# A change to a kernel

A Trainium2 kernel in raw Bass. Each change is traced through the code before it is run; then its result is given, and at the end why.

## The inputs

The reference program's inputs, by name, type and shape:

~~~text
L0_attn_x: float32 [4, 256, 512]
L0_attn_Wq: float32 [512, 512]
L0_attn_Wk: float32 [128, 512]
L0_attn_Wv: float32 [128, 512]
L0_attn_Wo: float32 [512, 512]
L0_ffn_W1: float32 [512, 2048]
L0_ffn_fc1_bias: float32 [2048]
L0_ffn_W2: float32 [2048, 512]
L0_ffn_fc2_bias: float32 [512]
L1_attn_w_qkv: float32 [768, 512]
L1_attn_b_qkv: float32 [768]
L1_attn_w_dense: float32 [512, 512]
L1_attn_b_dense: float32 [512]
L1_ffn_w12: float32 [1024, 512]
L1_ffn_b12: float32 [1024]
L1_ffn_w3: float32 [512, 512]
L1_ffn_b3: float32 [512]
~~~

## The kernel

This version passes the check below. Parts that the changes do not touch are left out, as marked.

~~~python
from contextlib import ExitStack
import numpy as np
import concourse.bass as bass
from concourse import mybir
F32 = mybir.dt.float32
F32R = mybir.dt.float32r
BF16 = mybir.dt.bfloat16
ALU = mybir.AluOpType
ACT = mybir.ActivationFunctionType
AX = mybir.AxisListType
P = 128
B, T, D = 4, 256, 512
HD = 16
NH, NKV = 32, 8
REP = NH // NKV
KT = D // P
QKV = (NH + 2 * NKV) * HD
S = 4
UH = NH // S
TT = T // P
NT = B * TT
HALF = B * T // 2
HT = HALF // P
ROWS = 96
MROW = 4 * HD
EPS = 1e-5
SCALES = (1.0 / 4.0, 1.0 / 16.0)
MASKED = -1e38
CHUNKS = (2048 // P, 512 // P)
ACC = (0, 1, 2, 6)
RAW = 3
BESIDE = 9
HID = (5, 4, 3, 7)
def parts(x):
    count = KT * (x[1] + 1) if x[0] == "up" else 4
    return [("part", x, p) for p in range(count - 1)] + [x]
def woven(main, side, ahead=0):
    o, done = [], 0
    for k, x in enumerate(main):
        o.append(x)
        want = len(side) * max(k + 1 - ahead, 0) // (len(main) - ahead)
        o += side[done:want]
        done = want
    return o
def attention_start(L):
    n0, u0 = B * L, B * S * L
    first = L == 0
    o = [("ln", n0), ("xn", n0, 0), ("xn", n0, 1), ("store_xn", n0)]
    if first:
        o += [("split", L, "attn", 2), ("stats", L, 1), ("split", L, "attn", 0), ("rstd", L, 1)]
    o += [("ln", n0 + 1)]
    for pair in (2, 0):
        o += parts(("qkv", n0, pair)) + [("store", n0, pair)]
    o += [("load_km", n0, 0), ("load_q", n0, 0), ("load_q", n0, 1)]
    if first:
        o += [("split", L, "attn", 1), ("stats", L, 2), ("rstd", L, 2)]
    o += parts(("qkv", n0, 1)) + [("store", n0, 1), ("load_ke", n0, 0)]
    if first:
        o += [("load_q", n0, 2), ("load_q", n0, 3), ("load_km", n0, 1), ("load_ke", n0, 1)]
    o += [("xn", n0 + 1, 0), ("xn", n0 + 1, 1), ("store_xn", n0 + 1), ("v", n0)]
    if first:
        o += [("stats", L, 3), ("rstd", L, 3)]
    for pair, u in ((0, u0), (1, u0 + 1)):
        proj = parts(("qkv", n0 + 1, pair)) + [("store", n0 + 1, pair)]
        ms = [("m", u, i) for i in range(8)]
        o += woven(ms, proj) if first else proj + ms
        if pair == 0:
            o += [("split", L, "attn", 3)] if first else [("load_km", n0, 1), ("load_ke", n0, 1)]
    k = o.index(("m", u0 + 1, 2))
    o = o[:k] + [("mt", u0), ("mrow", u0)] + o[k:]
    return o + ([("split", L, "attn", 4)] if first else [("load_q", n0, 2), ("load_q", n0, 3)])
def beside_units(n, L):
    b = n - B * L
    more = b < B - 1
    at = {(s, i): [] for s in range(S) for i in range(8)}
    def place(s, i, steps):
        for k, x in enumerate(steps):
            place_at = (s + (i + k) // 8, (i + k) % 8)
            at[place_at].append(x)
        return place_at
    def project(s, i, pair):
        end = place(s, i, parts(("qkv", n + 1, pair)))
        at[end].append(("store", n + 1, pair))
    if b > 0:
        place(0, 2, [("v", n)])
    if more:
        project(0, 2, 2)
        if b > 0:
            place(0, 0, parts(("qkv", n + 1, 0))[2:])
            at[0, 1].append(("store", n + 1, 0))
            project(2, 2, 1)
    if b > 0:
        place(0, 6, parts(("wo", n - 1, 0)))
        place(1, 1, parts(("wo", n - 1, 1)))
    if b + 2 < B:
        if L == 1:
            at[1, 5].append(("stats", L, b + 2))
            at[2, 0].append(("rstd", L, b + 2))
        at[2, 6].append(("ln", n + 2))
        at[3, 1].append(("xn", n + 2, 0))
        at[3, 4] += [("xn", n + 2, 1), ("store_xn", n + 2)]
        place(3, 6, parts(("qkv", n + 2, 0))[:2])
    if not more:
        at[2, 3].append(("split", L, "up", 0))
        at[2, 5].append(("split", L, "up", 1))
        at[2, 7].append(("split", L, "down", 0))
        place(3, 0, parts(("up", L, 0)))
        if L == 0:
            place(3, 4, parts(("up", L, 1)))
    return at
def attention_order(L):
    n0, u0, u1 = B * L, B * S * L, B * S * (L + 1)
    o = []
    for u in range(u0, u1):
        n, s = divmod(u, S)
        b = n - n0
        more = b < B - 1
        if s == 0:
            beside = beside_units(n, L)
        for i in range(8):
            if i == 0:
                if s == 0 and b > 0:
                    o += [("load_ke", n, 1), ("load_q", n, 3)]
                if s > 1 and more:
                    o += [("load_q", n + 1, s - 1)]
                if s == 2 and more:
                    o += [("load_km", n + 1, 1), ("load_ke", n + 1, 0)]
                if s > 0 and not more:
                    o += [("load_xf", L, s - 1)]
            o += [("st", u, i)]
            if u + 2 < u1:
                o += [("m", u + 2, i)]
            if i == 1 and u > u0:
                o += [("pv", u - 1, 1)]
            if i == 2 and u + 1 < u1:
                o += [("mt", u + 1), ("mrow", u + 1)]
            if i == 7 and s == 0 and more:
                o += [("load_km", n + 1, 0)]
            if i == 0 and s == 1 and more:
                o += [("load_q", n + 1, 0)]
            if i in (2, 3, 4, 5) and u > u0:
                o += [("norm", u - 1, i - 2)]
            if i == 5:
                o += [("pv", u, 0)]
            o += beside[s, i]
    o += [("load_xf", L, 3), ("pv", u1 - 1, 1)]
    o += [("norm", u1 - 1, k) for k in range(4)]
    o += [("hidden", L, 0), ("wo", n0 + B - 1, 0), ("wo", n0 + B - 1, 1)]
    return o + ([("up", L, 1)] if L == 1 else [])
def ffn_order(L):
    C = CHUNKS[L]
    first = 2 * C - BESIDE
    cut = L == 0
    o, late = [], []
    for c in range(2 * C + 1):
        part = []
# ... lines 157 to 164 left out
        if c >= 1:
# ... lines 166 to 168 left out
            if (c - 1) % C == C - 1:
                h = (c - 1) // C
                part += [("add", L, h)]
                if L == 1:
                    part += [("out", h)]
                elif h == 0:
                    part += [(kind, 1, b) for b in range(2) for kind in ("stats", "rstd")]
        if c + 1 < 2 * C:
            part += [("split", L, "down", c + 1)]
        if L == 0 and c % 4 == 2 and c < 20:
            part += [("split", 1, "attn", c // 4)]
        if cut:
            late += part
# ... lines 182 to 188 left out
def program_order():
    o = [("stats", 0, 0), ("rstd", 0, 0)] + attention_start(0)
    for L in range(2):
        o += attention_order(L) + ffn_order(L)
    return o
def work_banks(order, wk):
    bank, before, last, taken = {}, {}, {}, set()
    beside, recent = False, [3, 4, 5, 7]
    for step in order:
# ... lines 198 to 207 left out
            bank[x], before[x] = k, last.get(k)
            last[k] = x
            taken.add(k)
        if step in wk:
            taken.remove(bank[step])
            recent.remove(bank[step])
            recent.append(bank[step])
    return bank, before
def numbered(order, *kinds):
    return {x: k for k, x in enumerate(x for x in order if x[0] in kinds)}
def build(nc, x_in, attn_w, up_w, down_w, up_b, qkv_b, out_b, rope, out):
    order = program_order()
    wk = numbered(order, "m", "mt", "xn", "qkv", "v", "wo")
    cp = numbered(order, "xn", "qkv")
    sp = numbered(order, "split")
    stg = numbered(order, "store")
    stt = numbered(order, "stats")
    lns = numbered(order, "ln")
    ups = numbered(order, "up")
    downs = numbered(order, "down")
    adds = numbered(order, "add")
    bank_of, before = work_banks(order, wk)
# ... lines 230 to 237 left out
    hips = {x: k for k, x in enumerate(x for x in order if x[0] == "qkv" and x[1] >= B)}
    qscr = nc.dram_tensor("q_parts", (2 * B, S, 2 * HD, UH * T), F32, kind="Internal").ap()
    kscr = nc.dram_tensor("k_parts", (2 * B, 4, HD, NKV * T), F32, kind="Internal").ap()
    xscr = nc.dram_tensor("xn_parts", (2, 2, P, 2 * KT, HALF), F32, kind="Internal").ap()
    with ExitStack() as ctx:
        def sb(name, shape, dt=F32):
            return ctx.enter_context(nc.sbuf_tensor(name, shape, dt))
        def sem(name):
            return ctx.enter_context(nc.semaphore(name))
        banks = ctx.enter_context(nc.psum_tensor("banks", [P, 8, 512], F32))
# ... lines 248 to 253 left out
        xn = sb("xn", [P, TT, D])
# ... lines 255 to 272 left out
        table = sb("table", [P, 2, T])
        bias_qkv = sb("bias_qkv", [P, QKV // P])
        bias_up = sb("bias_up", [P, 24])
        bias_out = sb("bias_out", [P, 2, D], F32R)
        ones = sb("ones", [P, P], F32R)
        ident = sb("ident", [P, P])
        identb = sb("identb", [P, P], BF16)
# ... lines 280 to 287 left out
        rstd = sb("rstd", [P, NT])
# ... lines 289 to 291 left out
        bias_raw = probs[:, 0:2, :]
        hid_f = hid[:, 0]
        gate_f = hid[:, 1]
        x_loaded = [sem(f"x_loaded{b}") for b in range(B)]
        c_loaded = sem("c_loaded")
        made = sem("made")
        identb_made = sem("identb_made")
        bias_split = sem("bias_split")
        raw_loaded = [sem(f"raw_loaded{k}") for k in range(RAW)]
# ... lines 301 to 308 left out
        wk_emptied = sem("wk_emptied")
# ... lines 310 to 334 left out
        lo_done = sem("lo_done")
        bias_added = sem("bias_added")
        down_done = sem("down_done")
        added = sem("added")
        out_done = sem("out_done")
        def st_index(u, i):
            return 8 * u + i
        def unit(u):
            n, s = divmod(u, S)
            return n, s, s // 2
        def stores_in(layers, slot):
            return sum(k % 2 == slot for x, k in stg.items() if x[1] < B * layers)
        def work_bank(x):
            return bank_of[x]
        def last_fill(x, b):
            return [y for y in order[:order.index(x)] if bank_of.get(y) == b][-1]
        def stat_tiles(x):
            return range(TT * x[2], TT * x[2] + TT)
        def piece(L, what, k):
            if what == "attn":
                if k < 3:
                    to = [w_qkv[:, h, k, :, :] for h in range(2)]
                else:
                    to = [w_out[:, h, 2 * (k - 3):2 * (k - 3) + 2, :] for h in range(2)]
                return attn_w[L][:, k * 1024:(k + 1) * 1024], 1024, [y.rearrange("p k n -> p (k n)") for y in to]
            c = k % CHUNKS[L]
            if what == "up":
                n = 512 * (L + 1)
                return up_w[L][c], n, [w_up[:, k % 2, h, 0:n] for h in range(2)]
            return down_w[L][c], 512, [w_down[:, k % 2, h, :] for h in range(2)]
        def wait_weights_free(eng, L, what, k):
            if what == "attn" and L == 1:
                eng.wait_ge(wk_filled, wk[("wo", B - 1, 1)] + 1)
            if what == "up" and L == 1 and k < 2:
                eng.wait_ge(down_done, 2 * CHUNKS[0])
            if what == "up" and ups[("up", L, k)] >= 2:
                eng.wait_ge(up_done, ups[("up", L, k)] - 1)
            if what == "down" and downs[("down", L, k)] >= 2:
                eng.wait_ge(down_done, downs[("down", L, k)] - 1)
        IDENT, ZEROED, ONES_V, M_ROWS, ALL_MADE = 2, 3, 5, 6, 13
        block = ctx.enter_context(nc.Block())
        @block.sync
        def _(sp_):
            for b in range(B):
                if b == 2:
                    sp_.wait_ge(raw_loaded[2], 16)
                sp_.dma_start(x_res[:, TT * b:TT * b + TT, :],
                              x_in[b].rearrange("(t p) d -> p t d", p=P)).then_inc(x_loaded[b], 16)
            for dst, src in ((table[:, :, :], rope), (bias_qkv[:, :], qkv_b), (bias_up[:, :], up_b)):
                sp_.dma_start(dst, src).then_inc(c_loaded, 16)
            sp_.wait_ge(made, ZEROED)
            for row in (0, 32):
                sp_.dma_start(bias_raw[row:row + 2, :, :], out_b).then_inc(c_loaded, 16)
            for x in order:
                if x[0] == "store_xn":
                    n = x[1]
                    L, b = divmod(n, B)
                    sp_.wait_ge(wk_emptied, wk[("xn", n, 1)] + 1)
                    if n >= 1:
                        sp_.wait_ge(xn_stored, 16 * n)
                    sp_.dma_start(xscr[L, b // 2, :, :, (b % 2) * T:(b % 2) * T + T],
                                  xnT[:, :, :, :].rearrange("p h k t -> p (h k) t").bitcast(F32)).then_inc(xn_stored, 16)
                if x[0] == "store":
                    _, n, pair = x
                    k = stg[x]
                    if n < B:
                        sp_.wait_ge(wk_emptied, wk[("qkv", n, pair)] + 1)
                    else:
                        sp_.wait_ge(rot_lo, hips[("qkv", n, pair)] + 1)
                    if pair < 2:
                        for j in range(2):
                            dst = qscr[n, 2 * pair + j].rearrange("(h d) (g t) -> (d g) h t", h=2, g=UH)
                            sp_.dma_start(dst, stage[:, k % 2, :, j, :].bitcast(F32)).then_inc(staged[k % 2], 16)
                    else:
                        for j in range(2):
# ... lines 410 to 422 left out
                if x[0] in ("load_km", "load_ke"):
# ... lines 424 to 430 left out
                    elif n:
                        sp_.wait_ge(st_filled, st_index(S * (n - 1) + 2 * f + 1, 7) + 1)
                    sp_.dma_start(buf[0:4 * HD, 4 * f:4 * f + 4, :].rearrange("p g t -> p (g t)").bitcast(F32),
                                  kscr[n].rearrange("q d x -> (q d) x")[:, g]).then_inc(done, 16)
                if x[0] == "mrow":
                    u = x[1]
                    n, s, f = unit(u)
                    sp_.wait_ge(wk_emptied, wk[("mt", u)] + 1)
                    sp_.dma_start(big[MROW:MROW + 1, s, :, :].bitcast(F32),
                                  max_t[:, u % 2, :].bitcast(F32)).then_inc(m_loaded[s], 16)
                if x[0] == "load_xf":
                    _, L, e = x
                    h, part = divmod(e, 2)
                    sp_.wait_ge(xn_stored, 16 * B * (L + 1))
                    sp_.wait_ge(st_filled, st_index(S * (B * L + B - 1) + e, 7) + 1)
                    for rows in (slice(0, 64), slice(64, P)):
                        sp_.dma_start(big[rows, e, :, :].rearrange("p g t -> p (g t)").bitcast(F32),
# ... lines 448 to 458 left out
        def _(pool):
            def load(k, x):
                src, n, _ = piece(*x[1:])
                pool.dma_start(raw[:, k % RAW, 0:n], src).then_inc(raw_loaded[k % RAW], 16)
# ... lines 463 to 495 left out
            def in_order():
                pool.wait_ge(*last[0])
            for x in order:
# ... lines 499 to 509 left out
                if x[0] == "qkv" and x[1] >= B:
# ... lines 511 to 514 left out
                    if hips[x]:
                        pool.wait_ge(rot_done, hips[x])
                    in_order()
                    nc.gpsimd.tensor_tensor(rot_a[:, 0:w, :], qkv_v[:, 0:w, :],
                                            table[:, 0:1, :].to_broadcast([P, w, T]), ALU.mult).then_inc(rot_cos, 1)
                    last[0] = (rot_cos, hips[x] + 1)
                    pool.wait_ge(rot_hi, hips[x] + 1)
                    in_order()
                    nc.gpsimd.tensor_tensor(stage[:, k % 2, 1, 0:w, :], rot_b[:, 0:w, :],
                                            stage[:, k % 2, 0, 0:w, :].bitcast(F32), ALU.subtract).then_inc(rot_lo, 1)
                    last[0] = (rot_lo, hips[x] + 1)
        @block.tensor
        def _(pe):
            def work(x):
                k, y = bank_of[x], before[x]
                if y:
                    pe.wait_ge(wk_emptied, wk[y] + 1)
                if k == 7 and (not y or units_done[x] > units_done[y]):
                    pe.wait_ge(o_turned, units_done[x])
                if k in (4, 5) and y and hidden_done[x] > hidden_done[y]:
                    pe.wait_ge(lo_done, hidden_done[x])
                return k
            def three(out_ap, lhs, rhs, first, last, **kw):
                for j, (a, b_) in enumerate(((0, 0), (1, 0), (0, 1))):
                    mm = nc.tensor.matmul(out_ap, lhs(a), rhs(b_), start=first and j == 0, stop=last and j == 2, **kw)
                return mm
            pe.wait_ge(made, IDENT)
            for step in order:
# ... lines 543 to 547 left out
                def mine(groups):
                    w = len(groups) // count
                    return groups if part is None else groups[part * w:part * w + w]
                if x[0] == "xn":
# ... lines 552 to 554 left out
                    for c in range(KT):
                        mm = nc.tensor.transpose(banks[:, k, c * P:c * P + P], xn[:, t, c * P:c * P + P], ident[:, :])
                    mm.then_inc(wk_filled, 1)
                if x[0] == "qkv":
                    _, n, pair = x
                    k = work(x) if opens else work_bank(x)
                    if opens:
                        pe.wait_ge(wk_emptied, wk[("xn", n, 1)] + 1)
                        pe.wait_ge(lo_split, sp[("split", n // B, "attn", pair)] + 1)
                    for j, c in mine([(j, c) for j in range(2) for c in range(KT)]):
                        mm = three(banks[:, k, j * T:j * T + T],
                                   lambda h: w_qkv[:, h, pair, c, j * P:j * P + P], lambda h: xnT[:, h, c, :],
                                   c == 0, c == KT - 1)
                    if closes:
                        mm.then_inc(wk_filled, 1)
                if x[0] == "v":
                    n = x[1]
# ... lines 572 to 576 left out
                if x[0] == "m":
# ... lines 578 to 592 left out
                    if n >= B:
                        diagonal = banks[:, k, :].rearrange("p (r t) -> p r t", r=2)[:, :, t * P:t * P + P]
                        mm = nc.tensor.matmul(diagonal, identb[:, :], mask_qk[:, None, :].to_broadcast([P, 2, P]),
                                              start=False, stop=True, skip_group_check=True)
                    mm.then_inc(wk_filled, 1)
                if x[0] == "mt":
                    u = x[1]
                    n, s, f = unit(u)
                    k = work(x)
                    pe.wait_ge(wk_emptied, wk[("m", u, 7)] + 1)
                    for t in range(TT):
                        mm = nc.tensor.transpose(banks[0:UH, k, t * P:t * P + P], neg_max[:, s, t, :], ident[:, :])
                    mm.then_inc(wk_filled, 1)
                if x[0] == "st":
                    _, u, i = x
# ... lines 608 to 612 left out
                    if k == 0:
                        pe.wait_ge(made, ALL_MADE)
                    if x == ("st", B * S, 0):
                        pe.wait_ge(added, NT)
                    if i == 0:
                        pe.wait_ge(m_loaded[s], 16 * (n + 1))
                        pe.wait_ge(ke_loaded[f], 16 * (n + 1))
# ... lines 620 to 631 left out
                if x[0] == "pv":
# ... lines 633 to 637 left out
                    if x == ("pv", B * S, 0):
                        pe.wait_ge(added, NT)
                    if x == ("pv", B * S + 1, 0):
                        pe.wait_ge(wk_emptied, wk[last_fill(x, 7)] + 1)
                    if t == 0 and s == 0:
                        pe.wait_ge(wk_emptied, wk[("v", n)] + 1)
                    for g in range(4):
                        o = banks[32 * g:32 * g + 32, 6 + u % 2, :]
                        p_ = probs[:, 4 * t + g, :]
# ... lines 647 to 663 left out
                if x[0] == "up":
# ... lines 665 to 667 left out
                    if opens:
                        pe.wait_ge(lo_split, sp[("split", L, "up", c)] + 1)
                        if c % CHUNKS[L] == 0:
                            pe.wait_ge(xf_loaded[h], 64 * (L + 1))
                        if c < 2:
                            for k in hid_banks:
                                pe.wait_ge(wk_emptied, wk[last_fill(x, k)] + 1)
                            if 7 in hid_banks:
                                pe.wait_ge(o_turned, B * S * (L + 1))
                        else:
# ... lines 678 to 684 left out
                    if closes:
                        mm.then_inc(up_done, 1)
                if x[0] == "bias":
                    _, L, h = x
                    if h == 0:
                        pe.wait_ge(exp_done, 8 * B * S * (L + 1))
                        pe.wait_ge(o_turned, B * S * (L + 1))
                    else:
                        pe.wait_ge(added, 4 * (2 * L + h))
                    pe.wait_ge(bias_split, 1)
                    for t in range(HT):
                        nc.tensor.matmul(banks[:, ACC[t], :], ones[:, :], bias_out[:, L, :],
                                         start=True, stop=False, skip_group_check=True)
                if x[0] == "down":
                    _, L, c = x
                    if opens:
                        pe.wait_ge(lo_split, sp[("split", L, "down", c)] + 1)
                        pe.wait_ge(lo_done, downs[x] + 1)
                    for t in mine(range(HT)):
                        mm = three(banks[:, ACC[t], :], lambda h: hid_part[L][h][:, c % 2, t * P:t * P + P],
                                   lambda h: w_down[:, c % 2, h, :], False, c % CHUNKS[L] == CHUNKS[L] - 1,
                                   skip_group_check=True)
                    if closes:
                        mm.then_inc(down_done, 1)
        @block.scalar
        def _(act):
            copies = 0
            for x in order:
# ... lines 713 to 732 left out
                if x[0] == "qkv":
# ... lines 734 to 738 left out
                    if n < B:
                        if k >= 2:
                            act.wait_ge(staged[k % 2], 32 * (k // 2))
                        ins = nc.scalar.copy(stage[:, k % 2, 0, 0:w, :], bank[:, 0:w, :])
                    else:
                        if hips[x]:
                            act.wait_ge(rot_cos, hips[x])
                            act.wait_ge(wk_emptied, wk[next(y for y, k_ in hips.items() if k_ == hips[x] - 1)] + 1)
                        for j in range(w):
                            ins = nc.scalar.activation(qkv_v[:, j, :], bank[:, j, :], ACT.Identity,
                                                       bias=bias_qkv[:, 2 * pair + j:2 * pair + j + 1])
                    if pair == 2:
                        if n % B:
                            act.wait_ge(wk_filled, wk[("v", n - 1)] + 1)
                        elif n:
                            act.wait_ge(wk_filled, wk[("v", n - 1)] + 1)
                        if n < B:
                            ins = nc.scalar.copy(v_t[:, :], bank[:, 1, :])
                        else:
                            ins = nc.scalar.activation(v_t[:, :], bank[:, 1, :], ACT.Identity, bias=bias_qkv[:, 5:6])
                    ins.then_inc(wk_copied, 1)
                    if n >= B:
                        act.wait_ge(rot_done, hips[x] + 1)
                        act.wait_ge(staged[k % 2], 32 * (k // 2))
                        nc.scalar.copy(stage[:, k % 2, 0, 0:w, :], rot_b[:, 0:w, :]).then_inc(rot_hi, 1)
                if x[0] == "st":
# ... lines 765 to 785 left out
                if x[0] == "hidden":
                    _, L, c = x
                    k = ups[("up", L, c)]
                    hid_hi = hid_part[L][0]
                    act.wait_ge(up_done, k + 1)
                    act.wait_ge(c_loaded, 80)
                    cc = c % CHUNKS[L]
                    if c == 0:
                        act.wait_ge(pv_done, 2 * B * S * (L + 1) - 1)
                    if c == 0 and L == 1:
                        for e in range(2):
                            act.wait_ge(staged[e], 32 * stores_in(L + 1, e))
                    if L == 0:
                        bias = bias_up[:, cc:cc + 1]
# ... lines 800 to 814 left out
        def _(dve):
            steps = [0]
            def link(ins):
                steps[0] += 1
                ins.then_inc(stat_steps, 1)
                dve.wait_ge(stat_steps, steps[0])
            for x in order:
# ... lines 822 to 841 left out
                if x[0] == "rstd":
# ... lines 843 to 848 left out
                    link(nc.vector.tensor_tensor(rs1[:, t], rs1[:, t], var_e[:, t], ALU.mult))
                    link(nc.vector.tensor_scalar(rs1[:, t], rs1[:, t], -0.5, 1.5, ALU.mult, ALU.add))
                    link(nc.vector.tensor_tensor(rstd[:, t], rs0[:, t], rs1[:, t], ALU.mult))
                    if x == ("rstd", 0, B - 1):
                        nc.vector.tensor_copy(identb[:, :], ident[:, :]).then_inc(identb_made, 1)
                        dve.wait_ge(c_loaded, 80)
                        link(nc.vector.tensor_copy(bias_out[:, :, :], bias_raw[:, :, :]))
                        nc.vector.tensor_tensor(bias_out[32:64, :, :], bias_raw[32:64, :, :],
                                                bias_out[32:64, :, :].bitcast(F32), ALU.subtract).then_inc(bias_split, 1)
                if x[0] == "ln":
                    n = x[1]
                    for t in range(TT):
                        tile = TT * (n % B) + t
                        if n:
                            dve.wait_ge(wk_filled, wk[("xn", n - 1, t)] + 1)
                        nc.vector.tensor_scalar(xn[:, t, :], x_res[:, tile, :], mv[:, tile, 0:1], rstd[:, tile:tile + 1],
                                                ALU.subtract, ALU.mult).then_inc(ln_done, 1)
                if x[0] == "xn":
                    _, n, t = x
                    dve.wait_ge(wk_copied, cp[x] + 1)
                    nc.vector.tensor_tensor(xnT[:, 1, :, t * P:t * P + P],
                                            banks[:, work_bank(x), :].rearrange("p (k t) -> p k t", k=KT),
                                            xnT[:, 0, :, t * P:t * P + P].bitcast(F32), ALU.subtract).then_inc(wk_emptied, 1)
                if x[0] == "qkv":
                    _, n, pair = x
                    k = stg[("store", n, pair)]
                    w = 2 if pair < 2 else 1
                    dve.wait_ge(wk_copied, cp[x] + 1)
                    if n < B:
                        bank = banks[:, work_bank(x), :].rearrange("p (j t) -> p j t", j=2)
                        nc.vector.tensor_tensor(stage[:, k % 2, 1, 0:w, :], bank[:, 0:w, :],
                                                stage[:, k % 2, 0, 0:w, :].bitcast(F32), ALU.subtract).then_inc(wk_emptied, 1)
                    else:
                        if hips[x]:
                            dve.wait_ge(rot_lo, hips[x])
                        other = table[:, 1:2, :]
                        nc.vector.tensor_tensor(rot_b[0:64, 0:w, :], qkv_v[64:P, 0:w, :],
                                                other[64:P].to_broadcast([64, w, T]), ALU.mult).then_inc(rot_sin, 1)
                        nc.vector.tensor_tensor(rot_b[64:P, 0:w, :], qkv_v[0:64, 0:w, :],
                                                other[0:64].to_broadcast([64, w, T]), ALU.mult).then_inc(wk_emptied, 1)
                        dve.wait_ge(rot_sin, hips[x] + 1)
                        dve.wait_ge(wk_emptied, wk[x] + 1)
                        dve.wait_ge(rot_cos, hips[x] + 1)
                        nc.vector.tensor_tensor(rot_b[:, 0:w, :], rot_b[:, 0:w, :], rot_a[:, 0:w, :],
                                                ALU.add).then_inc(rot_done, 1)
                if x[0] == "v":
                    n = x[1]
                    dve.wait_ge(wk_filled, wk[x] + 1)
                    if n == 0:
                        dve.wait_ge(made, ONES_V)
                    if n:
                        dve.wait_ge(pv_done, 2 * S * n)
                    nc.vector.tensor_copy(v_sb[:, :, :, 0:HD],
                                          banks[:, work_bank(x), 0:TT * P].rearrange("p (t g d) -> p t g d", t=TT, g=NKV)
                                          ).then_inc(wk_emptied, 1)
                if x[0] == "m":
                    _, u, i = x
# ... lines 906 to 950 left out
                if x[0] == "hidden":
# ... lines 952 to 962 left out
                    if k >= 2:
                        dve.wait_ge(down_done, k - 1)
                    nc.vector.tensor_tensor(hid_lo[:, c % 2, :], hid_f[:, c % 2, :], hid_hi[:, c % 2, :].bitcast(F32),
                                            ALU.subtract).then_inc(lo_done, 1)
                if x[0] == "add":
                    _, L, h = x
                    dve.wait_ge(down_done, downs[("down", L, (h + 1) * CHUNKS[L] - 1)] + 1)
                    for t in range(HT):
                        nc.vector.tensor_tensor(x_res[:, HT * h + t, :], x_res[:, HT * h + t, :], banks[:, ACC[t], :],
                                                ALU.add).then_inc(added, 1)
_PERM_HEAD = [[4 * (4 * (s // 2) + g) + 2 * (s % 2) + r for g in range(4) for r in range(2)] for s in range(S)]
def _layouts(i):
    def q_rows(head_row):
        return np.array([head_row(_PERM_HEAD[s][h]) + d for s in range(S) for d in range(HD) for h in range(UH)])
    def kd(base):
        return np.array([base(g) + d for d in range(HD) for g in range(NKV)])
    def gd(base):
        return np.array([base(g) + d for g in range(NKV) for d in range(HD)])
    def by_part(w):
        return w.T.reshape(KT, P, -1).transpose(1, 0, 2)
# ... lines 983 to 990 left out
    attn = [np.concatenate([by_part(w).reshape(P, KT, 3, 2 * P).transpose(0, 2, 1, 3).reshape(P, -1),
                            o.reshape(P, -1)], 1) for w, o in zip((w0, w1), outs)]
# ... lines 993 to 996 left out
    up_b = np.concatenate([i["L0_ffn_fc1_bias"].reshape(-1, P), i["L1_ffn_b12"].reshape(-1, P)]).T
    zero = np.zeros(D, np.float32)
    out_b = np.stack([np.stack([i["L0_ffn_fc2_bias"], i["L1_ffn_b3"]]), np.stack([zero, i["L1_attn_b_dense"]])])
# ... lines 1000 to 1002 left out
    row = np.arange(P) // 8
    rope = np.stack([cos[row % 8], np.where((row < 8)[:, None], sin[row % 8], -sin[row % 8])], 1).astype(np.float32)
# ... lines 1005 to 1008 left out
def kernel(**inputs):
    import concourse.bacc as _bacc
    from concourse.bass_utils import run_bass_kernel_spmd as _run
    nc = _bacc.Bacc("TRN2", target_bir_lowering=False, num_devices=1)
    arrays = _layouts({k: np.asarray(v) for k, v in inputs.items()})
    a = {k: nc.dram_tensor(f"in_{k}", v.shape, F32, kind="ExternalInput").ap() for k, v in arrays.items()}
    out = nc.dram_tensor("out", (B, T, D), F32, kind="ExternalOutput").ap()
    build(nc, a["x"], [a["attn0"], a["attn1"]], [a["up0"], a["up1"]], [a["down0"], a["down1"]],
          a["up_b"], a["qkv_b"], a["out_b"], a["rope"], out)
    r = _run(nc, [{f"in_{k}": v for k, v in arrays.items()}], core_ids=[0])
    return r.results[0]["out"]
~~~

## The check

Each version is built for the chip and then run in the instruction-level simulator with its race detector on. The run must end, and the outputs must be finite and agree with the reference within bounds. A version can fail by a data race, a semaphore race, a deadlock, NaN or inf, wrong values, a read of memory that it has not written, or a refusal by the build. The simulator fills memory that was never written with NaN and refuses most reads of bytes that still belong to an earlier tile.

## Change 1, to the kernel above

~~~diff
--- before.py
+++ after.py
@@ -34,6 +34,11 @@
 def parts(x):
     count = KT * (x[1] + 1) if x[0] == "up" else 4
     return [("part", x, p) for p in range(count - 1)] + [x]
+def project(n, pair):
+    x = ("qkv", n, pair)
+    return parts(x) + [("drain", x)] + ([("round", x)] if n >= B else []) + [("store", n, pair)]
+def transposed(n):
+    return [("xn", n, 0), ("xn", n, 1), ("drain", ("xn", n, 0)), ("drain", ("xn", n, 1)), ("store_xn", n)]
 def woven(main, side, ahead=0):
     o, done = [], 0
     for k, x in enumerate(main):
@@ -45,23 +50,21 @@
 def attention_start(L):
     n0, u0 = B * L, B * S * L
     first = L == 0
-    o = [("ln", n0), ("xn", n0, 0), ("xn", n0, 1), ("store_xn", n0)]
+    o = [("ln", n0)] + transposed(n0)
     if first:
         o += [("split", L, "attn", 2), ("stats", L, 1), ("split", L, "attn", 0), ("rstd", L, 1)]
     o += [("ln", n0 + 1)]
     for pair in (2, 0):
-        o += parts(("qkv", n0, pair)) + [("store", n0, pair)]
+        o += project(n0, pair)
     o += [("load_km", n0, 0), ("load_q", n0, 0), ("load_q", n0, 1)]
     if first:
-        o += [("split", L, "attn", 1), ("stats", L, 2), ("rstd", L, 2)]
-    o += parts(("qkv", n0, 1)) + [("store", n0, 1), ("load_ke", n0, 0)]
+        o += [("split", L, "attn", 1)]
+    o += project(n0, 1) + [("load_ke", n0, 0)]
     if first:
         o += [("load_q", n0, 2), ("load_q", n0, 3), ("load_km", n0, 1), ("load_ke", n0, 1)]
-    o += [("xn", n0 + 1, 0), ("xn", n0 + 1, 1), ("store_xn", n0 + 1), ("v", n0)]
-    if first:
-        o += [("stats", L, 3), ("rstd", L, 3)]
+    o += transposed(n0 + 1) + [("v", n0)]
     for pair, u in ((0, u0), (1, u0 + 1)):
-        proj = parts(("qkv", n0 + 1, pair)) + [("store", n0 + 1, pair)]
+        proj = project(n0 + 1, pair)
         ms = [("m", u, i) for i in range(8)]
         o += woven(ms, proj) if first else proj + ms
         if pair == 0:
@@ -78,35 +81,27 @@
             place_at = (s + (i + k) // 8, (i + k) % 8)
             at[place_at].append(x)
         return place_at
-    def project(s, i, pair):
-        end = place(s, i, parts(("qkv", n + 1, pair)))
-        at[end].append(("store", n + 1, pair))
     if b > 0:
-        place(0, 2, [("v", n)])
+        place(0, 3, [("v", n)])
     if more:
-        project(0, 2, 2)
+        place(0, 2, project(n + 1, 2))
         if b > 0:
-            place(0, 0, parts(("qkv", n + 1, 0))[2:])
-            at[0, 1].append(("store", n + 1, 0))
-            project(2, 2, 1)
+            place(0, 0, project(n + 1, 0)[2:])
+            place(2, 1, project(n + 1, 1))
     if b > 0:
         place(0, 6, parts(("wo", n - 1, 0)))
         place(1, 1, parts(("wo", n - 1, 1)))
     if b + 2 < B:
-        if L == 1:
-            at[1, 5].append(("stats", L, b + 2))
-            at[2, 0].append(("rstd", L, b + 2))
+        at[1, 5].append(("stats", L, b + 2))
+        at[2, 0].append(("rstd", L, b + 2))
         at[2, 6].append(("ln", n + 2))
-        at[3, 1].append(("xn", n + 2, 0))
-        at[3, 4] += [("xn", n + 2, 1), ("store_xn", n + 2)]
+        place(3, 1, transposed(n + 2))
         place(3, 6, parts(("qkv", n + 2, 0))[:2])
     if not more:
         at[2, 3].append(("split", L, "up", 0))
         at[2, 5].append(("split", L, "up", 1))
         at[2, 7].append(("split", L, "down", 0))
-        place(3, 0, parts(("up", L, 0)))
-        if L == 0:
-            place(3, 4, parts(("up", L, 1)))
+        place(3, 0, parts(("up", L, 0))[:4])
     return at
 def attention_order(L):
     n0, u0, u1 = B * L, B * S * L, B * S * (L + 1)
@@ -134,7 +129,7 @@
                 o += [("pv", u - 1, 1)]
             if i == 2 and u + 1 < u1:
                 o += [("mt", u + 1), ("mrow", u + 1)]
-            if i == 7 and s == 0 and more:
+            if i == 1 and s == 1 and more:
                 o += [("load_km", n + 1, 0)]
             if i == 0 and s == 1 and more:
                 o += [("load_q", n + 1, 0)]
@@ -143,7 +138,10 @@
             if i == 5:
                 o += [("pv", u, 0)]
             o += beside[s, i]
-    o += [("load_xf", L, 3), ("pv", u1 - 1, 1)]
+    rest = parts(("up", L, 0))[4:] if L == 1 else parts(("up", L, 1))
+    if L == 0:
+        o += rest[:1]
+    o += [("load_xf", L, 3), ("pv", u1 - 1, 1)] + rest[1 - L:]
     o += [("norm", u1 - 1, k) for k in range(4)]
     o += [("hidden", L, 0), ("wo", n0 + B - 1, 0), ("wo", n0 + B - 1, 1)]
     return o + ([("up", L, 1)] if L == 1 else [])
@@ -171,10 +169,10 @@
                 part += [("add", L, h)]
                 if L == 1:
                     part += [("out", h)]
-                elif h == 0:
-                    part += [(kind, 1, b) for b in range(2) for kind in ("stats", "rstd")]
         if c + 1 < 2 * C:
             part += [("split", L, "down", c + 1)]
+        if L == 0 and C < c < C + 5:
+            part += [(("stats", "rstd")[(c - C - 1) % 2], 1, (c - C - 1) // 2)]
         if L == 0 and c % 4 == 2 and c < 20:
             part += [("split", 1, "attn", c // 4)]
         if cut:
@@ -208,16 +206,19 @@
             bank[x], before[x] = k, last.get(k)
             last[k] = x
             taken.add(k)
-        if step in wk:
-            taken.remove(bank[step])
-            recent.remove(bank[step])
-            recent.append(bank[step])
+        if step[0] == "drain" or step in wk and step[0] not in ("xn", "qkv"):
+            x = step[1] if step[0] == "drain" else step
+            taken.remove(bank[x])
+            recent.remove(bank[x])
+            recent.append(bank[x])
     return bank, before
 def numbered(order, *kinds):
     return {x: k for k, x in enumerate(x for x in order if x[0] in kinds)}
 def build(nc, x_in, attn_w, up_w, down_w, up_b, qkv_b, out_b, rope, out):
     order = program_order()
     wk = numbered(order, "m", "mt", "xn", "qkv", "v", "wo")
+    em = {x: k for k, x in enumerate(x[1] if x[0] == "drain" else x for x in order
+                                     if x[0] in ("m", "mt", "v", "wo", "drain"))}
     cp = numbered(order, "xn", "qkv")
     sp = numbered(order, "split")
     stg = numbered(order, "store")
@@ -293,6 +294,7 @@
         hid_f = hid[:, 0]
         gate_f = hid[:, 1]
         x_loaded = [sem(f"x_loaded{b}") for b in range(B)]
+        bias_loaded = sem("bias_loaded")
         c_loaded = sem("c_loaded")
         made = sem("made")
         identb_made = sem("identb_made")
@@ -335,6 +337,7 @@
         lo_done = sem("lo_done")
         bias_added = sem("bias_added")
         down_done = sem("down_done")
+        acc_filled = sem("acc_filled")
         added = sem("added")
         out_done = sem("out_done")
         def st_index(u, i):
@@ -375,30 +378,33 @@
         block = ctx.enter_context(nc.Block())
         @block.sync
         def _(sp_):
-            for b in range(B):
-                if b == 2:
-                    sp_.wait_ge(raw_loaded[2], 16)
+            def load_x(b):
                 sp_.dma_start(x_res[:, TT * b:TT * b + TT, :],
                               x_in[b].rearrange("(t p) d -> p t d", p=P)).then_inc(x_loaded[b], 16)
-            for dst, src in ((table[:, :, :], rope), (bias_qkv[:, :], qkv_b), (bias_up[:, :], up_b)):
-                sp_.dma_start(dst, src).then_inc(c_loaded, 16)
+            load_x(0)
+            load_x(1)
             sp_.wait_ge(made, ZEROED)
             for row in (0, 32):
-                sp_.dma_start(bias_raw[row:row + 2, :, :], out_b).then_inc(c_loaded, 16)
+                sp_.dma_start(bias_raw[row:row + 2, :, :], out_b).then_inc(bias_loaded, 16)
             for x in order:
                 if x[0] == "store_xn":
                     n = x[1]
                     L, b = divmod(n, B)
-                    sp_.wait_ge(wk_emptied, wk[("xn", n, 1)] + 1)
+                    sp_.wait_ge(wk_emptied, em[("xn", n, 1)] + 1)
                     if n >= 1:
                         sp_.wait_ge(xn_stored, 16 * n)
                     sp_.dma_start(xscr[L, b // 2, :, :, (b % 2) * T:(b % 2) * T + T],
                                   xnT[:, :, :, :].rearrange("p h k t -> p (h k) t").bitcast(F32)).then_inc(xn_stored, 16)
+                    if n == 1:
+                        load_x(2)
+                        load_x(3)
+                        for dst, src in ((table[:, :, :], rope), (bias_qkv[:, :], qkv_b), (bias_up[:, :], up_b)):
+                            sp_.dma_start(dst, src).then_inc(c_loaded, 16)
                 if x[0] == "store":
                     _, n, pair = x
                     k = stg[x]
                     if n < B:
-                        sp_.wait_ge(wk_emptied, wk[("qkv", n, pair)] + 1)
+                        sp_.wait_ge(wk_emptied, em[("qkv", n, pair)] + 1)
                     else:
                         sp_.wait_ge(rot_lo, hips[("qkv", n, pair)] + 1)
                     if pair < 2:
@@ -435,7 +441,7 @@
                 if x[0] == "mrow":
                     u = x[1]
                     n, s, f = unit(u)
-                    sp_.wait_ge(wk_emptied, wk[("mt", u)] + 1)
+                    sp_.wait_ge(wk_emptied, em[("mt", u)] + 1)
                     sp_.dma_start(big[MROW:MROW + 1, s, :, :].bitcast(F32),
                                   max_t[:, u % 2, :].bitcast(F32)).then_inc(m_loaded[s], 16)
                 if x[0] == "load_xf":
@@ -518,6 +524,11 @@
                     nc.gpsimd.tensor_tensor(rot_a[:, 0:w, :], qkv_v[:, 0:w, :],
                                             table[:, 0:1, :].to_broadcast([P, w, T]), ALU.mult).then_inc(rot_cos, 1)
                     last[0] = (rot_cos, hips[x] + 1)
+                if x[0] == "round":
+                    x = x[1]
+                    _, n, pair = x
+                    w = 2 if pair < 2 else 1
+                    k = stg[("store", n, pair)]
                     pool.wait_ge(rot_hi, hips[x] + 1)
                     in_order()
                     nc.gpsimd.tensor_tensor(stage[:, k % 2, 1, 0:w, :], rot_b[:, 0:w, :],
@@ -528,7 +539,7 @@
             def work(x):
                 k, y = bank_of[x], before[x]
                 if y:
-                    pe.wait_ge(wk_emptied, wk[y] + 1)
+                    pe.wait_ge(wk_emptied, em[y] + 1)
                 if k == 7 and (not y or units_done[x] > units_done[y]):
                     pe.wait_ge(o_turned, units_done[x])
                 if k in (4, 5) and y and hidden_done[x] > hidden_done[y]:
@@ -559,7 +570,7 @@
                     _, n, pair = x
                     k = work(x) if opens else work_bank(x)
                     if opens:
-                        pe.wait_ge(wk_emptied, wk[("xn", n, 1)] + 1)
+                        pe.wait_ge(wk_emptied, em[("xn", n, 1)] + 1)
                         pe.wait_ge(lo_split, sp[("split", n // B, "attn", pair)] + 1)
                     for j, c in mine([(j, c) for j in range(2) for c in range(KT)]):
                         mm = three(banks[:, k, j * T:j * T + T],
@@ -599,7 +610,7 @@
                     u = x[1]
                     n, s, f = unit(u)
                     k = work(x)
-                    pe.wait_ge(wk_emptied, wk[("m", u, 7)] + 1)
+                    pe.wait_ge(wk_emptied, em[("m", u, 7)] + 1)
                     for t in range(TT):
                         mm = nc.tensor.transpose(banks[0:UH, k, t * P:t * P + P], neg_max[:, s, t, :], ident[:, :])
                     mm.then_inc(wk_filled, 1)
@@ -613,7 +624,7 @@
                     if k == 0:
                         pe.wait_ge(made, ALL_MADE)
                     if x == ("st", B * S, 0):
-                        pe.wait_ge(added, NT)
+                        pe.wait_ge(added, NT - 1)
                     if i == 0:
                         pe.wait_ge(m_loaded[s], 16 * (n + 1))
                         pe.wait_ge(ke_loaded[f], 16 * (n + 1))
@@ -638,9 +649,9 @@
                     if x == ("pv", B * S, 0):
                         pe.wait_ge(added, NT)
                     if x == ("pv", B * S + 1, 0):
-                        pe.wait_ge(wk_emptied, wk[last_fill(x, 7)] + 1)
+                        pe.wait_ge(wk_emptied, em[last_fill(x, 7)] + 1)
                     if t == 0 and s == 0:
-                        pe.wait_ge(wk_emptied, wk[("v", n)] + 1)
+                        pe.wait_ge(wk_emptied, em[("v", n)] + 1)
                     for g in range(4):
                         o = banks[32 * g:32 * g + 32, 6 + u % 2, :]
                         p_ = probs[:, 4 * t + g, :]
@@ -671,7 +682,7 @@
                             pe.wait_ge(xf_loaded[h], 64 * (L + 1))
                         if c < 2:
                             for k in hid_banks:
-                                pe.wait_ge(wk_emptied, wk[last_fill(x, k)] + 1)
+                                pe.wait_ge(wk_emptied, em[last_fill(x, k)] + 1)
                             if 7 in hid_banks:
                                 pe.wait_ge(o_turned, B * S * (L + 1))
                         else:
@@ -689,10 +700,10 @@
                     if h == 0:
                         pe.wait_ge(exp_done, 8 * B * S * (L + 1))
                         pe.wait_ge(o_turned, B * S * (L + 1))
-                    else:
-                        pe.wait_ge(added, 4 * (2 * L + h))
                     pe.wait_ge(bias_split, 1)
                     for t in range(HT):
+                        if h == 1:
+                            pe.wait_ge(added, HT * 2 * L + t + 1)
                         nc.tensor.matmul(banks[:, ACC[t], :], ones[:, :], bias_out[:, L, :],
                                          start=True, stop=False, skip_group_check=True)
                 if x[0] == "down":
@@ -704,6 +715,8 @@
                         mm = three(banks[:, ACC[t], :], lambda h: hid_part[L][h][:, c % 2, t * P:t * P + P],
                                    lambda h: w_down[:, c % 2, h, :], False, c % CHUNKS[L] == CHUNKS[L] - 1,
                                    skip_group_check=True)
+                        if c % CHUNKS[L] == CHUNKS[L] - 1 and t < HT - 1:
+                            mm.then_inc(acc_filled, 1)
                     if closes:
                         mm.then_inc(down_done, 1)
         @block.scalar
@@ -743,7 +756,7 @@
                     else:
                         if hips[x]:
                             act.wait_ge(rot_cos, hips[x])
-                            act.wait_ge(wk_emptied, wk[next(y for y, k_ in hips.items() if k_ == hips[x] - 1)] + 1)
+                            act.wait_ge(wk_emptied, em[next(y for y, k_ in hips.items() if k_ == hips[x] - 1)] + 1)
                         for j in range(w):
                             ins = nc.scalar.activation(qkv_v[:, j, :], bank[:, j, :], ACT.Identity,
                                                        bias=bias_qkv[:, 2 * pair + j:2 * pair + j + 1])
@@ -757,7 +770,11 @@
                         else:
                             ins = nc.scalar.activation(v_t[:, :], bank[:, 1, :], ACT.Identity, bias=bias_qkv[:, 5:6])
                     ins.then_inc(wk_copied, 1)
-                    if n >= B:
+                if x[0] == "round":
+                        x = x[1]
+                        _, n, pair = x
+                        k = stg[("store", n, pair)]
+                        w = 2 if pair < 2 else 1
                         act.wait_ge(rot_done, hips[x] + 1)
                         act.wait_ge(staged[k % 2], 32 * (k // 2))
                         nc.scalar.copy(stage[:, k % 2, 0, 0:w, :], rot_b[:, 0:w, :]).then_inc(rot_hi, 1)
@@ -788,7 +805,7 @@
                     k = ups[("up", L, c)]
                     hid_hi = hid_part[L][0]
                     act.wait_ge(up_done, k + 1)
-                    act.wait_ge(c_loaded, 80)
+                    act.wait_ge(c_loaded, 48)
                     cc = c % CHUNKS[L]
                     if c == 0:
                         act.wait_ge(pv_done, 2 * B * S * (L + 1) - 1)
@@ -849,12 +866,6 @@
                     link(nc.vector.tensor_tensor(rs1[:, t], rs1[:, t], var_e[:, t], ALU.mult))
                     link(nc.vector.tensor_scalar(rs1[:, t], rs1[:, t], -0.5, 1.5, ALU.mult, ALU.add))
                     link(nc.vector.tensor_tensor(rstd[:, t], rs0[:, t], rs1[:, t], ALU.mult))
-                    if x == ("rstd", 0, B - 1):
-                        nc.vector.tensor_copy(identb[:, :], ident[:, :]).then_inc(identb_made, 1)
-                        dve.wait_ge(c_loaded, 80)
-                        link(nc.vector.tensor_copy(bias_out[:, :, :], bias_raw[:, :, :]))
-                        nc.vector.tensor_tensor(bias_out[32:64, :, :], bias_raw[32:64, :, :],
-                                                bias_out[32:64, :, :].bitcast(F32), ALU.subtract).then_inc(bias_split, 1)
                 if x[0] == "ln":
                     n = x[1]
                     for t in range(TT):
@@ -863,13 +874,15 @@
                             dve.wait_ge(wk_filled, wk[("xn", n - 1, t)] + 1)
                         nc.vector.tensor_scalar(xn[:, t, :], x_res[:, tile, :], mv[:, tile, 0:1], rstd[:, tile:tile + 1],
                                                 ALU.subtract, ALU.mult).then_inc(ln_done, 1)
-                if x[0] == "xn":
+                if x[0] == "drain" and x[1][0] == "xn":
+                    x = x[1]
                     _, n, t = x
                     dve.wait_ge(wk_copied, cp[x] + 1)
                     nc.vector.tensor_tensor(xnT[:, 1, :, t * P:t * P + P],
                                             banks[:, work_bank(x), :].rearrange("p (k t) -> p k t", k=KT),
                                             xnT[:, 0, :, t * P:t * P + P].bitcast(F32), ALU.subtract).then_inc(wk_emptied, 1)
-                if x[0] == "qkv":
+                if x[0] == "drain" and x[1][0] == "qkv":
+                    x = x[1]
                     _, n, pair = x
                     k = stg[("store", n, pair)]
                     w = 2 if pair < 2 else 1
@@ -879,6 +892,7 @@
                         nc.vector.tensor_tensor(stage[:, k % 2, 1, 0:w, :], bank[:, 0:w, :],
                                                 stage[:, k % 2, 0, 0:w, :].bitcast(F32), ALU.subtract).then_inc(wk_emptied, 1)
                     else:
+                        dve.wait_ge(c_loaded, 48)
                         if hips[x]:
                             dve.wait_ge(rot_lo, hips[x])
                         other = table[:, 1:2, :]
@@ -887,7 +901,7 @@
                         nc.vector.tensor_tensor(rot_b[64:P, 0:w, :], qkv_v[0:64, 0:w, :],
                                                 other[0:64].to_broadcast([64, w, T]), ALU.mult).then_inc(wk_emptied, 1)
                         dve.wait_ge(rot_sin, hips[x] + 1)
-                        dve.wait_ge(wk_emptied, wk[x] + 1)
+                        dve.wait_ge(wk_emptied, em[x] + 1)
                         dve.wait_ge(rot_cos, hips[x] + 1)
                         nc.vector.tensor_tensor(rot_b[:, 0:w, :], rot_b[:, 0:w, :], rot_a[:, 0:w, :],
                                                 ALU.add).then_inc(rot_done, 1)
@@ -895,6 +909,11 @@
                     n = x[1]
                     dve.wait_ge(wk_filled, wk[x] + 1)
                     if n == 0:
+                        nc.vector.tensor_copy(identb[:, :], ident[:, :]).then_inc(identb_made, 1)
+                        dve.wait_ge(bias_loaded, 32)
+                        link(nc.vector.tensor_copy(bias_out[:, :, :], bias_raw[:, :, :]))
+                        nc.vector.tensor_tensor(bias_out[32:64, :, :], bias_raw[32:64, :, :],
+                                                bias_out[32:64, :, :].bitcast(F32), ALU.subtract).then_inc(bias_split, 1)
                         dve.wait_ge(made, ONES_V)
                     if n:
                         dve.wait_ge(pv_done, 2 * S * n)
@@ -966,8 +985,11 @@
                                             ALU.subtract).then_inc(lo_done, 1)
                 if x[0] == "add":
                     _, L, h = x
-                    dve.wait_ge(down_done, downs[("down", L, (h + 1) * CHUNKS[L] - 1)] + 1)
                     for t in range(HT):
+                        if t < HT - 1:
+                            dve.wait_ge(acc_filled, (HT - 1) * adds[x] + t + 1)
+                        else:
+                            dve.wait_ge(down_done, downs[("down", L, (h + 1) * CHUNKS[L] - 1)] + 1)
                         nc.vector.tensor_tensor(x_res[:, HT * h + t, :], x_res[:, HT * h + t, :], banks[:, ACC[t], :],
                                                 ALU.add).then_inc(added, 1)
 _PERM_HEAD = [[4 * (4 * (s // 2) + g) + 2 * (s % 2) + r for g in range(4) for r in range(2)] for s in range(S)]
~~~

### Trace

1. The diff, hunk by hunk.
- `project`, `transposed`: new steps `drain` and `round`; both `xn` tiles go before their drains.
- `attention_start`, `beside_units`: use the new lists; `stats`/`rstd` of layer 0 move into the attention loop; `v` goes to (0,3), layer-1 `up` keeps four parts beside.
- `attention_order`: `load_km` goes to (1,1); the remaining `up` parts follow the last `st`.
- `ffn_order`: layer-1 `stats`/`rstd` are spread over c = C+1..C+4.
- `work_banks`: a bank of `xn`/`qkv` is released at `drain`. `em` numbers `wk_emptied`.
- Sync: `bias_loaded` (2 DMAs), `c_loaded` (3 DMAs), x tiles 2 and 3 after `store_xn` 1.
- Pool, ACT: the rounding half goes to `round`. DVE: `xn`/`qkv` work goes to `drain`; the bias split goes to `v` 0.
- PE: `added` `NT - 1` for `st`; per-bank waits in `bias`; `acc_filled` in `down`; DVE `add` waits per bank.

2. Is `em` the true order of `wk_emptied`? The printed increments come from DVE: `drain` of `xn`, `drain` of `qkv` (one each), `v`, and by the numbering `m`, `mt`, `wo`. `em` lists exactly `("m", "mt", "v", "wo", "drain")` in `order`, mapping a drain to its `x[1]`. For L=0: xn(0,0)=0, xn(0,1)=1, qkv(0,2)=2. `store_xn` 0 waits 2, after both lo tiles. The layer-1 qkv drain increments only on its second multiply. All printed `wk_emptied` waits use `em`; left-out waits cannot be checked.

3. Does rebinding `x` trigger another branch? Pool's `round` is the last branch of its loop. On ACT, `round` stands after the `qkv` branch, so `x = ("qkv", ...)` meets only `st` and `hidden` among the printed tests. On DVE, after `x = ("xn", ...)` the next test asks for `"drain"` and fails. After the qkv drain come `v`, `m`, `hidden`, `add`. No branch runs twice. The `round` body on ACT has deeper indentation but is uniform.

4. Do beside steps keep dependencies backward in `order`? Layer 1, b=1: `project(n+1,0)[2:]` puts part 2 at (0,0), x (0,1), drain (0,2), round (0,3), store (0,4). Pair 2: parts (0,2)-(0,4), x (0,5), drain (0,6), round (0,7), store (1,0). Pair 1: parts from (2,1), x (2,4), drain (2,5), round (2,6), store (2,7). ACT at the pair 2 `qkv` waits `rot_cos` and `em` of pair 0, whose drain is earlier. DVE's drain waits `rot_lo` = `hips[x]`, from the previous round at (0,3). Pool's `rot_done` wait refers to the previous drain. Everything waited for is earlier in `order`.
   Loads: `load_q` (n+1,0) at (1,0) needs the pair 0 store at (0,4); `load_km` at (1,1) needs the store at (1,0); `load_q` (n+1,2) at (3,0) needs the store at (2,7). For b=0 pairs 0 and 1 were stored in `attention_start`. The old `load_km` place (0,7) would have preceded the new store; the move closes that. m(u+2,0) of the next n is issued at (2,0), after (1,1).

5. Are there enough banks while two stay taken? `pv` takes `6 + u % 2`, so work beside attention can be expected in 3, 4, 5; the selection in `work_banks` is left out. At (0,2) m and mt run with only qkv 0 taken, then qkv 2 opens, then qkv 0 drains. At (3,1) and (3,2) the two xn open; m at (3,3) runs before the drain with two taken, leaving one. The drain of xn 0 follows at (3,3), of xn 1 at (3,4), before the qkv part at (3,6). At (0,6) the drain is appended before the first `wo` part. Three suffice.

6. v_t: ACT at `qkv` (n+1,2), at (0,5), waits `wk_filled` of `v` n, at (0,3) on PE. DVE's `v` waits `pv_done` `2 * S * n`, whose last `pv(u - 1, 1)` is at (0,1). First `pv` of n is at (0,5) and waits `em[("v", n)]`. These are backward too.

7. Staging: each store adds 32 to `staged[k % 2]`. At `round`, `32 * (k // 2)` covers all earlier stores of that slot; pool's lo waits `rot_hi`. rot_b is not rewritten until `rot_lo`, and `rot_lo` follows `rot_hi`, so ACT's read of rot_b is covered.

8. Constants. `c_loaded` now reaches 48, and ACT's `hidden` and DVE's layer-1 drain wait 48. The pool reads `table` and ACT reads `bias_qkv` in layer 1 without a printed wait; ACT's layer-0 `hidden` waited all three loads earlier in its stream, and pool follows ACT's outputs. DVE lost its own 80 wait with the removed block, and the added 48 restores it.
   The bias copy waits `bias_loaded` 32, i.e. both DMAs, themselves after `made` ZEROED. bias_raw lies in `probs`; can `exp` overwrite it early? st(0,0) waits `m_loaded`, whose DMA follows DVE's `mt` drain, later in DVE's stream than `v` 0, and the `link` plus FIFO put the bias reads first. The Trainium skill says the VectorE queue is strict FIFO, though a same-engine read-after-write needs a semaphore; `link` supplies that for `bias_out`. `identb_made` and `bias_split` are consumed only later.

9. x tiles 2 and 3 load after `store_xn` 1, in `attention_start(0)`; stats(0,2) now stands at (1,5) of b=0, rstd at (2,0), `ln` at (2,6). No earlier printed reader exists. For layer 1, stats(1,0) comes at c=17, after `add(0,0)` at c=16; rstd(1,1) at c=20 of 32. `ffn_order` is partly left out, but `part` keeps c order.

10. Accumulators. In the last `down` chunk, t=0,1,2 increment `acc_filled`, t=3 `down_done`; each part holds one t. `add` waits `3 * adds[x] + t + 1`: 1,2,3 for the first, 10,11,12 for the fourth. PE matmuls complete in program order, as the Trainium skill states on the TensorE page, so the counts name the banks. DVE reads ACC[0] while PE writes ACC[1]: different banks, no collision. `bias` h=1 waits `8L + t + 1`: L=0 gives 1..4, L=1 gives 9..12, each just after DVE finished that bank.
    `NT - 1` = 7 leaves only ACC[3] = bank 6 unread. Does st touch 6? The `st` bank lines are left out, but `pv` owns 6 and 7 and the work banks are 3, 4, 5, leaving 0, 1, 2; pv(16,0), bank 6, still waits `NT`.

11. The moved `up`. L=0: `rest[:1]` opens up(0,1) before `pv(u1 - 1, 1)`, as it did at (3,4). Could it wait on `o_turned` of the last unit? Only if 7 is in its banks; the same opening already stood before that pv, and HID begins 5, 4, so bank 7 is not needed. L=1: first four of eight parts, rest after pv; the up(1,1) step stays at the end. `last_fill` finds no new filler, since m ends at s=1 and mt at s=2 of the last n. Both halves of x for h=0 are loaded at s=1 and s=2.

12. Weighing. No fault was found in the printed lines. The riskiest new access is DVE reading an accumulator bank while PE is still in the last `down` chunk, closed by `dve.wait_ge(acc_filled, (HT - 1) * adds[x] + t + 1)`; next is `added` `NT - 1`, closed by the pv wait on `NT`. What remains open is a left-out wait that might still use an old index, or the left-out bank choice. The forecast is a pass.

Verdict before the run: it passes the check (chance of passing: 83 in 100).

### Result

The version passed the check.

## Why change 1 passed

A near version deadlocked:

~~~text
DeadlockException: Deadlock detected!
simulate(): machine quiescent with 5 timeline(s) still parked — deadlock:
  Core 0: SP waits for an instruction of its own.
  Core 0: SP is stuck at I-107 (EventSemaphore, just before kernel.py:439): staged1 (Sem123) is 64 and must be >= 96. SP I-110 (DMACopy, kernel.py:417) would add 16, but comes 2 instructions after this wait, on the same engine; 19 more instructions would add to it.
  Core 0: ACT is stuck at I-5394 (EventSemaphore, just before kernel.py:794): st_filled (Sem136) is 16 and must be >= 17. PE I-1236 (Matmult, kernel.py:634) would add 1, but comes 1 instruction after I-1235, where PE is stuck; 239 more instructions would add to it.
[cut]
~~~

From that version to this one:

~~~diff
--- before.py
+++ after.py
@@ -88,5 +88,5 @@
         if b > 0:
             place(0, 0, project(n + 1, 0)[2:])
-            place(2, 2, project(n + 1, 1))
+            place(2, 1, project(n + 1, 1))
     if b > 0:
         place(0, 6, parts(("wo", n - 1, 0)))
@@ -130,5 +130,5 @@
             if i == 2 and u + 1 < u1:
                 o += [("mt", u + 1), ("mrow", u + 1)]
-            if i == 7 and s == 0 and more:
+            if i == 1 and s == 1 and more:
                 o += [("load_km", n + 1, 0)]
             if i == 0 and s == 1 and more:
~~~

The easiest place to break is the SP queue. `drain` and `round` lengthen a projection, so its `store` comes later in `order`, while the loads that read the stored scratch sit at fixed cells. Within a cell, `o += beside[s, i]` comes after the loads.

For layer 0, b=0, `place(0, 2, project(n + 1, 2))` puts the `store` at (0,7); in layer 1 `round` pushes it to (1,0). The near version issued `load_km` at (0,7), ahead of the store in both. The message shows it: SP waits for `staged1` at 64 to reach 96, and I-110, which would add 16, comes later on SP itself. The counts fit: stores 1 and 3 give 64, and store 5, pair 2 of n=1, gives 96. ACT's wait for `st_filled` 17 is likely a consequence: the `mrow` of unit 2 is queued behind SP's wait, and `st` needs `m_loaded`.

`if i == 1 and s == 1 and more:` puts the load after the store. `place(2, 1, project(n + 1, 1))` likewise ends in layer 1 with the store at (2,7). From (2,2) it would fall at (3,0), behind `("load_q", n + 1, s - 1)`; that second block is not run, and its wait is not printed. The deciding rule, from the message and the code: an engine cannot pass its own wait for an increment that it issues later.

On a chip. No chip run of this version is shown, and a pass in the simulator leaves that open.

The trace in hindsight. Step 4 decided it: for layer 1 it placed the three stores and three of the loads in the cells, and it noted that `load_km` at (0,7) "would have preceded the new store", which is the near version's deadlock. Step 12 ranked the accumulator reads as riskier.

One step is false. Step 10 says "the work banks are 3, 4, 5"; the code has `recent = [3, 4, 5, 7]`. Bank 6 is still outside that list.

Steps 5 and 11 rested on the left-out bank choice in `work_banks` and on left-out `hid_banks`; step 10 also rested on unprinted `st` banks. The pass settles for the simulator that these, and the left-out waits, held.

To carry over. When steps are inserted between a computation and its store, recompute the cell of each store for both layers and check that every load waiting on it comes later in the same engine's order, including the order inside one cell.
